# Independent indirect scatters into the expert-row buffer and the result buffer, with separate padding rows for each MoE tile

A Trainium2 kernel in Tile, reviewed for correctness before it was run.

## The reference

~~~python
import numpy as np
import jax
import jax.numpy as jnp
def _softmax(x, axis=-1):
    return jax.nn.softmax(x, axis=axis)
def _gelu(x):
    return jax.nn.gelu(x, approximate=True)
def _silu(x):
    return jax.nn.silu(x)
def _sigmoid(x):
    return jax.nn.sigmoid(x)
def _layernorm(x, axis=-1, eps=1e-05):
    m = jnp.mean(x, axis=axis, keepdims=True)
    v = jnp.var(x, axis=axis, keepdims=True)
    return (x - m) / jnp.sqrt(v + eps)
def _scatter_add(tgt, idx, src, axis=0):
    return tgt.at[idx].add(src)
def _segment_sum(src, seg, n):
    return jax.ops.segment_sum(src, seg, n)
kernel_name = 'mk_sandwich_d1_jaxref_r4_72d827'
def setup_inputs(seed: int=0):
    np.random.seed(seed)
    _w = jnp.asarray
    def _L0_attn_setup():
        import jax, jax.numpy as jnp
        import numpy as np
        D_MODEL = 256
        NUM_HEADS = 16
        D_H = D_MODEL // NUM_HEADS
        BATCH, SEQ = (4, 512)
        key = jax.random.key(seed)
        kx, kq, kk, kv, ko = jax.random.split(key, 5)
        sigma = (2.0 / (D_MODEL + D_MODEL)) ** 0.5
        def trunc(k):
            return jax.random.truncated_normal(k, -3.0, 3.0, (D_MODEL, D_MODEL), dtype=jnp.float32) * sigma
        return {'x': jax.random.normal(kx, (BATCH, SEQ, D_MODEL), dtype=jnp.float32), 'Wq': trunc(kq), 'Wk': trunc(kk), 'Wv': trunc(kv), 'Wo': trunc(ko)}
    _L0_attn_in = _L0_attn_setup()
    def _L0_ffn_setup():
        import jax, jax.numpy as jnp
        import numpy as np
        ALPHA = 1.702
        LIMIT = 7.0
        TOP_K = 2
        key = jax.random.key(seed)
        ks = jax.random.split(key, 4)
        B, S, H, E, I = (2, 256, 256, 8, 512)
        return {'hidden_states': jax.random.normal(ks[0], (B, S, H), jnp.float32), 'router_weight': jax.random.normal(ks[1], (E, H), jnp.float32), 'router_bias': jnp.zeros((E,), jnp.float32), 'gate_up_proj': jax.random.normal(ks[2], (E, H, 2 * I), jnp.float32) * 0.02, 'gate_up_bias': jnp.zeros((E, 2 * I), jnp.float32), 'down_proj': jax.random.normal(ks[3], (E, I, H), jnp.float32) * 0.02, 'down_bias': jnp.zeros((E, H), jnp.float32)}
    _L0_ffn_in = _L0_ffn_setup()
    _d = {'L0_attn_x': _L0_attn_in['x'], 'L0_attn_Wq': _L0_attn_in['Wq'], 'L0_attn_Wk': _L0_attn_in['Wk'], 'L0_attn_Wv': _L0_attn_in['Wv'], 'L0_attn_Wo': _L0_attn_in['Wo'], 'L0_ffn_router_weight': _L0_ffn_in['router_weight'], 'L0_ffn_router_bias': _L0_ffn_in['router_bias'], 'L0_ffn_gate_up_proj': _L0_ffn_in['gate_up_proj'], 'L0_ffn_gate_up_bias': _L0_ffn_in['gate_up_bias'], 'L0_ffn_down_proj': _L0_ffn_in['down_proj'], 'L0_ffn_down_bias': _L0_ffn_in['down_bias']}
    _x0 = _d['L0_attn_x']
    _d['L0_attn_x'] = jax.random.normal(jax.random.fold_in(jax.random.key(seed), 1), (8, 1024, 256), dtype=_x0.dtype)
    del _x0
    return _d
def reference(L0_attn_x, L0_attn_Wq, L0_attn_Wk, L0_attn_Wv, L0_attn_Wo, L0_ffn_router_weight, L0_ffn_router_bias, L0_ffn_gate_up_proj, L0_ffn_gate_up_bias, L0_ffn_down_proj, L0_ffn_down_bias):
    def _L0_attn_ref(x, Wq, Wk, Wv, Wo):
        import jax, jax.numpy as jnp
        import numpy as np
        D_MODEL = 256
        NUM_HEADS = 16
        D_H = D_MODEL // NUM_HEADS
        BATCH, SEQ = (4, 512)
        B, S, D = x.shape
        H, Dh = (NUM_HEADS, D_H)
        q = jnp.einsum('oi,bsi->bso', Wq, x)
        k = jnp.einsum('oi,bsi->bso', Wk, x)
        v = jnp.einsum('oi,bsi->bso', Wv, x)
        q = q.reshape(B, S, H, Dh).transpose(0, 2, 1, 3)
        k = k.reshape(B, S, H, Dh).transpose(0, 2, 1, 3)
        v = v.reshape(B, S, H, Dh).transpose(0, 2, 1, 3)
        scale = 1.0 / jnp.sqrt(jnp.asarray(Dh, dtype=x.dtype))
        score = jnp.einsum('bhnd,bhmd->bhnm', q, k) * scale
        causal = jnp.tril(jnp.ones((S, S), dtype=bool))
        score = jnp.where(causal, score, -jnp.inf)
        attn = jax.nn.softmax(score, axis=-1)
        out = jnp.einsum('bhnm,bhmd->bhnd', attn, v)
        out = out.transpose(0, 2, 1, 3).reshape(B, S, D)
        return jnp.einsum('oi,bsi->bso', Wo, out)
    def _L0_ffn_ref(hidden_states, router_weight, router_bias, gate_up_proj, gate_up_bias, down_proj, down_bias):
        import jax, jax.numpy as jnp
        import numpy as np
        ALPHA = 1.702
        LIMIT = 7.0
        TOP_K = 2
        B, S, H = hidden_states.shape
        E, _, two_I = gate_up_proj.shape
        I = two_I // 2
        flat = hidden_states.reshape(B * S, H)
        logits = flat @ router_weight.T + router_bias
        scores = jax.nn.softmax(logits, axis=-1)
        topk_w, topk_idx = jax.lax.top_k(scores, TOP_K)
        gu = jnp.einsum('th,ehn->ten', flat, gate_up_proj) + gate_up_bias
        gate = jnp.minimum(gu[..., :I], LIMIT)
        up = jnp.clip(gu[..., I:], -LIMIT, LIMIT)
        glu = gate * jax.nn.sigmoid(gate * ALPHA)
        act = (up + 1.0) * glu
        down = jnp.einsum('tei,eih->teh', act, down_proj) + down_bias
        gathered = jnp.take_along_axis(down, topk_idx[:, :, None], axis=1)
        out = (gathered * topk_w[:, :, None]).sum(axis=1)
        return out.reshape(B, S, H)
    x = L0_attn_x
    x = x + _layernorm(_L0_attn_ref(_layernorm(x, axis=-1), L0_attn_Wq, L0_attn_Wk, L0_attn_Wv, L0_attn_Wo), axis=-1)
    x = x + _layernorm(_L0_ffn_ref(_layernorm(x, axis=-1), L0_ffn_router_weight, L0_ffn_router_bias, L0_ffn_gate_up_proj, L0_ffn_gate_up_bias, L0_ffn_down_proj, L0_ffn_down_bias), axis=-1)
    return x
_drawn_inputs = setup_inputs
def setup_inputs(seed=0):
    import zlib
    import numpy as np
    out = dict(_drawn_inputs(seed))
    spreads = {'L0_ffn_router_bias': (0.0, 0.486),
     'L0_ffn_gate_up_bias': (0.0, 0.1),
     'L0_ffn_down_bias': (0.0, 0.1)}
    factors = {}
    for name, (base, spread) in spreads.items():
        noise = np.random.default_rng([zlib.crc32(name.encode()), seed]).standard_normal(out[name].shape)
        drawn = base * np.exp(spread * noise) if base else spread * noise
        out[name] = jnp.asarray(drawn.astype(out[name].dtype))
    for name, factor in factors.items():
        out[name] = (out[name] * factor).astype(out[name].dtype)
    return out
~~~

## The kernel before

This version passed the check below.

~~~python
import itertools
from collections import deque
from contextlib import ExitStack
import concourse.bass as bass
import concourse.tile as tile
from concourse import mybir
from concourse.bass import ds, ts
from concourse.masks import make_identity
from concourse._compat import with_exitstack
F32 = mybir.dt.float32
AF = mybir.ActivationFunctionType
ALU = mybir.AluOpType
AX = mybir.AxisListType
PSUM = bass.MemoryType.PSUM
P = 128
EPS = 1e-5
NEG = -3.0e38
ALPHA = 1.702
LIMIT = 7.0
def lockstep(*gens):
    live = list(gens)
    while live:
        for g in list(live):
            if next(g, "end") == "end":
                live.remove(g)
@with_exitstack
def attn_moe_kernel(
    ctx: ExitStack,
    tc: tile.TileContext,
    x: bass.AP,
    wq: bass.AP,
    wk: bass.AP,
    wv: bass.AP,
    wo: bass.AP,
    router_w: bass.AP,
    router_b: bass.AP,
    gate_up: bass.AP,
    gate_up_b: bass.AP,
    down: bass.AP,
    down_b: bass.AP,
    out: bass.AP,
):
    nc = tc.nc
    B, S, D = x.shape
    H = 16
    DH = D // H
    HS = 32
    HG = P // HS
    NG = H // HG
    VS = DH + 1
    KT = D // P
    NB = S // P
    QC = 512
    NC = S // QC
    E = router_w.shape[0]
    FF = down.shape[1]
    FT = FF // P
    TB = 512
    NT = B * S // TB
    NTB = TB // P
    I32 = mybir.dt.int32
    TOPK = 2
    TS = 256
    TN = TS // P
    R = B * S + TS
    ROWS = E * R + TS
    NTILES = (B * S * TOPK - E) // TS + E
    const = ctx.enter_context(tc.tile_pool(name="const", bufs=1))
    small = ctx.enter_context(tc.tile_pool(name="small", bufs=4))
    dram = ctx.enter_context(tc.tile_pool(name="dram", bufs=1, space=bass.MemoryType.DRAM))
    x1_dram = [
        dram.tile([P, NTB, D], F32, tag=f"x1d{t}", name=f"x1d{t}") for t in range(NT)
    ]
    xs_dram = dram.tile([ROWS, D + 1], F32, name="xsd")
    yt_dram = dram.tile([B * S * TOPK + TS, D], F32, name="ytd")
    bias_dram = dram.tile([E, P, 2 * FT + D], F32, name="biasd")
    x_t = x.rearrange("b (t n p) d -> (b t) p n d", p=P, n=NTB)
    out_t = out.rearrange("b (t n p) d -> (b t) p n d", p=P, n=NTB)
    ident = const.tile([P, P], F32, name="ident")
    make_identity(nc, ident)
    nhalf = const.tile([P, NTB], F32, name="nhalf")
    nc.gpsimd.memset(nhalf, -0.5)
    cmask = const.tile([P, QC], F32, name="cmask")
    nc.gpsimd.memset(cmask, 0.0)
    nc.gpsimd.affine_select(
        out=cmask[:, QC - P :], in_=cmask[:, QC - P :], compare_op=ALU.is_ge, fill=NEG,
        base=0, pattern=[[-1, P]], channel_multiplier=1,
    )
    lower = const.tile([P, NTB, E, E], F32, name="lower")
    nc.gpsimd.memset(lower, 1.0)
    nc.gpsimd.affine_select(
        out=lower, in_=lower, compare_op=ALU.is_gt, fill=0.0,
        base=0, pattern=[[0, NTB], [1, E], [-1, E]], channel_multiplier=0,
    )
    upper = const.tile([P, NTB, E, E], F32, name="upper")
    nc.gpsimd.memset(upper, 1.0)
    nc.gpsimd.affine_select(
        out=upper, in_=upper, compare_op=ALU.is_gt, fill=0.0,
        base=0, pattern=[[0, NTB], [-1, E], [1, E]], channel_multiplier=0,
    )
    before = const.tile([P, P], F32, name="before")
    nc.gpsimd.memset(before, 1.0)
    nc.gpsimd.affine_select(
        out=before, in_=before, compare_op=ALU.is_gt, fill=0.0,
        base=0, pattern=[[1, P]], channel_multiplier=-1,
    )
    ones = const.tile([P, P], F32, name="ones")
    nc.gpsimd.memset(ones, 1.0)
    region = const.tile([P, NTB, E], F32, name="region")
    nc.gpsimd.iota(
        region, pattern=[[0, NTB], [R, E]], base=0, channel_multiplier=0,
        allow_small_or_imprecise_dtypes=True,
    )
    zeros = const.tile([P, TN, D + 1], F32, name="zeros")
    nc.gpsimd.memset(zeros, 0.0)
    nc.gpsimd.iota(
        zeros[:, :, D], pattern=[[P, TN]], base=B * S * TOPK, channel_multiplier=1,
        allow_small_or_imprecise_dtypes=True,
    )
    place = const.tile([P, NTB], F32, name="place")
    nc.gpsimd.iota(
        place, pattern=[[TOPK, NTB]], base=0, channel_multiplier=TOPK * NTB,
        allow_small_or_imprecise_dtypes=True,
    )
    wT = {
        name: const.tile([P, KT, D], F32, name=f"w{name}T") for name in ("q", "k", "v", "o")
    }
    rwT = const.tile([P, KT, E], F32, name="rwT")
    rbias = const.tile([P, NTB, E], F32, name="rbias")
    slots = const.tile([P, NT, TOPK, NTB], I32, name="slots")
    chosen_w = const.tile([P, NT, TOPK, NTB], F32, name="chosen_w")
    count = const.tile([P, E], F32, name="count")
    nc.gpsimd.memset(count, 0.0)
    attn = ExitStack()
    xp = attn.enter_context(tc.tile_pool(name="xload", bufs=2))
    def load_x(b):
        xt = xp.tile([P, NB, D], F32, tag="x", name=f"x_{b}")
        for t in range(NB // NTB):
            nc.sync.dma_start(out=xt[:, ts(t, NTB), :], in_=x_t[b * (NB // NTB) + t])
        return xt
    xs = {0: load_x(0)}
    with tc.tile_pool(name="wprep", bufs=2) as wp, tc.tile_pool(
        name="wprep_ps", bufs=2, space=PSUM
    ) as wps:
        for name, w in (("q", wq), ("k", wk), ("v", wv), ("o", wo)):
            wr = wp.tile([P, KT, D], F32, tag="wr")
            nc.sync.dma_start(out=wr, in_=w.rearrange("(t p) i -> p t i", p=P))
            for kt in range(KT):
                ps = wps.tile([P, KT, P], F32, tag="wps")
                for ot in range(KT):
                    nc.tensor.transpose(ps[:, ot, :], wr[:, ot, ts(kt, P)], ident)
                psf = ps.rearrange("p t o -> p (t o)")
                if name == "q":
                    nc.scalar.activation(wT[name][:, kt, :], psf, AF.Copy, scale=DH**-0.5)
                else:
                    nc.vector.tensor_copy(wT[name][:, kt, :], psf)
        rwr = wp.tile([E, D], F32, tag="rwr")
        nc.sync.dma_start(out=rwr, in_=router_w)
        ps = wps.tile([P, KT, E], F32, tag="wps")
        for kt in range(KT):
            nc.tensor.transpose(ps[:, kt, :], rwr[:, ts(kt, P)], ident[:E, :E])
        nc.vector.tensor_copy(rwT, ps)
        gubr = wp.tile([E * 2 * FT, P], F32, tag="gubr")
        nc.sync.dma_start(out=gubr, in_=gate_up_b.rearrange("e (c p) -> (e c) p", p=P))
        ps = wps.tile([P, E * 2 * FT], F32, tag="wps")
        nc.tensor.transpose(ps, gubr, ident[: E * 2 * FT, : E * 2 * FT])
        bias = wp.tile([P, E, 2 * FT + D], F32, tag="bias")
        nc.vector.tensor_copy(bias[:, :, : 2 * FT], ps.rearrange("p (e c) -> p e c", e=E))
        nc.vector.tensor_scalar(
            bias[:, :, FT : 2 * FT], bias[:, :, FT : 2 * FT], 1.0, None, ALU.add
        )
        for e in range(E):
            nc.sync.dma_start(
                out=bias[:, e, 2 * FT :], in_=down_b[e].partition_broadcast(P)
            )
        nc.sync.dma_start(out=bias_dram.rearrange("e p c -> p e c"), in_=bias)
        for n in range(NTB):
            nc.sync.dma_start(out=rbias[:, n, :], in_=router_b.partition_broadcast(P))
    def ln_stats(src, nb):
        st = small.tile([P, NTB, 6], F32, tag="st", name="st")
        mv = small.tile([P, NTB, 2], F32, tag="mv", name="mv")
        for n in range(nb):
            nc.vector.bn_stats(st[:, n, :], src[:, n, :])
            nc.vector.bn_aggr(mv[:, n, :], st[:, n, :])
        ve = small.tile([P, NTB], F32, tag="ve", name="ve")
        nc.vector.tensor_scalar(
            ve[:, :nb], mv[:, :nb, 1:2].rearrange("p n c -> p (n c)"), EPS, None, ALU.add
        )
        rstd = small.tile([P, NTB], F32, tag="rstd", name="rstd")
        nc.gpsimd.tensor_tensor(rstd[:, :nb], ve[:, :nb], nhalf[:, :nb], ALU.pow)
        return mv, rstd
    def ln_apply(dst, src, mv, rstd, n):
        nc.vector.tensor_scalar(
            dst, src, mv[:, n, 0:1], rstd[:, n : n + 1], ALU.subtract, ALU.mult
        )
    with attn:
        ap1 = attn.enter_context(tc.tile_pool(name="attn1", bufs=1))
        ap2 = attn.enter_context(tc.tile_pool(name="attn2", bufs=2))
        ptp = attn.enter_context(tc.tile_pool(name="pt", bufs=3))
        ps_a = attn.enter_context(tc.tile_pool(name="ps_a", bufs=3, space=PSUM))
        ps_b = attn.enter_context(tc.tile_pool(name="ps_b", bufs=3, space=PSUM))
        ps_v = attn.enter_context(tc.tile_pool(name="ps_v", bufs=1, space=PSUM))
        ps_m = attn.enter_context(tc.tile_pool(name="ps_m", bufs=1, space=PSUM))
        NU = 3
        vps, qPs, kPs = [], [], []
        uns, xnTs = {}, {}
        for i in range(2):
            vp = ap1.tile([P, NB, H * VS + HS - VS], F32, name=f"vpad{i}")
            nc.gpsimd.memset(vp, 1.0)
            vps.append(vp)
        for i in range(NU):
            qPs.append(ap1.tile([P, S], F32, name=f"qP{i}"))
            kp = ap1.tile([P, S], F32, name=f"kP{i}")
            nc.gpsimd.memset(kp, 1.0)
            kPs.append(kp)
        def prep(b):
            xt = xs[b]
            xnT = ap1.tile([P, KT, S], F32, tag="xnT", name=f"xnT_{b}")
            xnTs[b] = xnT
            for t in range(NB // NTB):
                mv, rstd = ln_stats(xt[:, ts(t, NTB), :], NTB)
                yield
                xn = ap2.tile([P, NTB, D], F32, tag="xn", name=f"xn_{b}_{t}")
                for n in range(NTB):
                    ln_apply(xn[:, n, :], xt[:, t * NTB + n, :], mv, rstd, n)
                yield
                for kt in range(KT):
                    ps = ps_m.tile([P, NTB, P], F32, tag="m", name=f"xps_{b}_{t}_{kt}")
                    for n in range(NTB):
                        nc.tensor.transpose(ps[:, n, :], xn[:, n, ts(kt, P)], ident)
                    nc.scalar.copy(xnT[:, kt, ts(t, TB)], ps.rearrange("p n c -> p (n c)"))
                    yield
            for n2 in range(NB // 2):
                ps = ps_m.tile([P, 2, D], F32, tag="m", name=f"vps_{b}_{n2}")
                for k in range(2):
                    for kt in range(KT):
                        nc.tensor.matmul(
                            ps[:, k, :], lhsT=xnT[:, kt, ts(2 * n2 + k, P)], rhs=wT["v"][:, kt, :],
                            start=(kt == 0), stop=(kt == KT - 1),
                        )
                nc.scalar.copy(
                    vps[b % 2][:, ts(n2, 2), : H * VS].rearrange(
                        "p n (h c) -> p n h c", c=VS
                    )[:, :, :, :DH],
                    ps.rearrange("p n (h d) -> p n h d", d=DH),
                )
                yield
        def project(b):
            for g2 in range(NG // 2):
                for name in ("q", "k"):
                    un = ap1.tile([P, S], F32, tag=f"un{name}{g2}", name=f"un{name}_{b}_{g2}")
                    uns[b, g2, name] = un
                    for c in range(NC):
                        ps = ps_m.tile([P, QC], F32, tag="m", name=f"pj{name}_{b}_{g2}_{c}")
                        for kt in range(KT):
                            nc.tensor.matmul(
                                ps, lhsT=wT[name][:, kt, ts(g2, P)], rhs=xnTs[b][:, kt, ts(c, QC)],
                                start=(kt == 0), stop=(kt == KT - 1),
                            )
                        nc.scalar.copy(un[:, ts(c, QC)], ps)
                        yield
        def spread(u):
            b, g = divmod(u, NG)
            for name, dsts in (("q", qPs), ("k", kPs)):
                for hh in range(HG):
                    nc.sync.dma_start(
                        out=dsts[u % NU][ds(hh * HS, DH), :],
                        in_=uns[b, g // 2, name][ds((g % 2 * HG + hh) * DH, DH), :],
                    )
        A_TILES, B_TILES = [], []
        for c in reversed(range(NC)):
            i0, n = c * QC // P, QC // P
            A_TILES += [(i0 + i, cc, QC) for cc in range(c) for i in range(n)]
            A_TILES += [(i0 + i, c, (i + 1) * P) for i in reversed(range(n))]
            B_TILES += [(c, j, max(0, (j - i0) * P)) for j in range(i0 + n)]
        def maxima_tiles(u):
            b, g = divmod(u, NG)
            qP, kP = qPs[u % NU], kPs[u % NU]
            mx = ap2.tile([P, HG, NB, NC], F32, tag="mx", name=f"mx_{u}")
            nc.gpsimd.memset(mx, NEG)
            def rows(c):
                n = QC // P
                nm = ap2.tile([P, HG, n], F32, tag="nm", name=f"nm_{u}_{c}")
                nc.vector.tensor_reduce(nm, mx[:, :, ts(c, n), :], AX.X, ALU.max, negate=True)
                yield
                ps = ps_m.tile([HG * n, P], F32, tag="m", name=f"nmps_{u}_{c}")
                nc.tensor.transpose(ps, nm.rearrange("p h i -> p (h i)"), ident)
                nmT = ap2.tile([HG * n, P], F32, tag="nmT", name=f"nmT_{u}_{c}")
                nc.vector.tensor_copy(nmT, ps)
                for hh in range(HG):
                    nc.sync.dma_start(
                        out=qP[hh * HS + DH : hh * HS + DH + 1, ts(c, QC)].rearrange(
                            "o (i q) -> o i q", q=P
                        ),
                        in_=nmT[ts(hh, n), :],
                    )
                yield
            left = {c: sum(i * P // QC == c for i, _, _ in A_TILES) for c in range(NC)}
            def head(k, hh):
                i, c, w = A_TILES[k]
                r = ds(hh * HS, DH)
                ps = ps_a.tile([P, QC], F32, tag="a", name=f"sa_{u}_{k}_{hh}")
                nc.tensor.matmul(
                    ps[:, :w], lhsT=qP[r, ts(i, P)], rhs=kP[r, ds(c * QC, w)],
                    start=True, stop=True,
                )
                def reduce():
                    m = mx[:, hh, i, c : c + 1]
                    if c == i * P // QC:
                        nc.vector.tensor_tensor_reduce(
                            out=ps[:, :w], in0=ps[:, :w], in1=cmask[:, QC - w :],
                            scale=1.0, scalar=NEG, op0=ALU.add, op1=ALU.max, accum_out=m,
                        )
                    else:
                        nc.vector.tensor_reduce(m, ps[:, :w], AX.X, ALU.max)
                return reduce
            def done(k):
                c = A_TILES[k][0] * P // QC
                left[c] -= 1
                if not left[c]:
                    back.appendleft(rows(c))
            return head, done
        def values_tiles(u):
            b, g = divmod(u, NG)
            qP, kP, vp = qPs[u % NU], kPs[u % NU], vps[b % 2]
            state = {}
            def head(k, hh):
                c, j, off = B_TILES[k]
                if k not in state:
                    state[k] = ptp.tile([P, HG, QC], F32, tag="pT", name=f"pT_{u}_{k}")
                pT = state[k]
                r = ds(hh * HS, VS)
                ps = ps_b.tile([P, QC], F32, tag="b", name=f"sb_{u}_{k}_{hh}")
                nc.tensor.matmul(
                    ps[:, off:], lhsT=kP[r, ts(j, P)], rhs=qP[r, ds(c * QC + off, QC - off)],
                    start=True, stop=True,
                )
                def exps():
                    nc.scalar.activation(pT[:, hh, off:], ps[:, off:], AF.Exp)
                return exps
            def masked(k):
                c, j, off = B_TILES[k]
                if j * P >= c * QC:
                    d = state[k][:, :, off : off + P]
                    nc.gpsimd.affine_select(
                        out=d, in_=d, compare_op=ALU.is_ge, fill=0.0,
                        base=0, pattern=[[0, HG], [1, P]], channel_multiplier=-1,
                    )
            def weighted(k):
                c, j, off = B_TILES[k]
                last = j == (c + 1) * QC // P - 1
                if j == 0:
                    state["av"] = ps_v.tile([P, QC], F32, tag="v", name=f"av_{u}_{c}")
                av, pT = state["av"], state.pop(k)
                for hh in range(HG):
                    nc.tensor.matmul(
                        av[ds(hh * HS, HS), off:],
                        lhsT=vp[:, j, ds((g * HG + hh) * VS, HS)],
                        rhs=pT[:, hh, off:],
                        start=(j == 0), stop=last,
                    )
                if last:
                    avs = ap2.tile([P, QC], F32, tag="avs", name=f"avs_{u}_{c}")
                    nc.scalar.copy(avs, av)
                    back.appendleft(normalize(u, c, avs))
            return head, masked, weighted
        a_toks = {}
        def normalize(u, c, avs):
            b, g = divmod(u, NG)
            n = QC // P
            if (b, c) not in a_toks:
                a_toks[b, c] = ap2.tile([P, n, H, DH], F32, tag=f"atok{c}", name=f"atok_{b}_{c}")
            a = a_toks[b, c]
            ps = ps_m.tile([P, n, P], F32, tag="m", name=f"avt_{u}_{c}")
            for i in range(n):
                nc.tensor.transpose(ps[:, i, :], avs[:, ts(i, P)], ident)
            ph = ps.rearrange("p i (h r) -> p i h r", r=HS)
            rec = ap2.tile([P, n, HG], F32, tag="rec", name=f"rec_{u}_{c}")
            nc.vector.reciprocal(rec, ph[:, :, :, DH : DH + 1].rearrange("p i h o -> p i (h o)"))
            nc.vector.tensor_tensor(
                a[:, :, ts(g, HG), :], ph[:, :, :, :DH],
                rec.unsqueeze(3).to_broadcast([P, n, HG, DH]), ALU.mult,
            )
            if g == NG - 1:
                back.appendleft(finish(b, c))
            yield
        def finish(b, c):
            a = a_toks.pop((b, c)).rearrange("p n h d -> p n (h d)")
            aT = ap2.tile([P, KT, QC], F32, tag="aT", name=f"aT_{b}_{c}")
            for kt in range(KT):
                ps = ps_m.tile([P, NTB, P], F32, tag="m", name=f"aps_{b}_{c}_{kt}")
                for n in range(NTB):
                    nc.tensor.transpose(ps[:, n, :], a[:, n, ts(kt, P)], ident)
                nc.scalar.copy(aT[:, kt, :], ps.rearrange("p n q -> p (n q)"))
                yield
            y = ap2.tile([P, NTB, D], F32, tag="y", name=f"y_{b}_{c}")
            for n2 in range(NTB // 2):
                ps = ps_m.tile([P, 2, D], F32, tag="m", name=f"yps_{b}_{c}_{n2}")
                for k in range(2):
                    for kt in range(KT):
                        nc.tensor.matmul(
                            ps[:, k, :], lhsT=aT[:, kt, ts(n2 * 2 + k, P)], rhs=wT["o"][:, kt, :],
                            start=(kt == 0), stop=(kt == KT - 1),
                        )
                nc.scalar.copy(y[:, ts(n2, 2), :], ps)
                yield
            mv, rstd = ln_stats(y, NTB)
            yield
            for n in range(NTB):
                ln_apply(y[:, n, :], y[:, n, :], mv, rstd, n)
            nc.gpsimd.tensor_tensor(y, y, xs[b][:, ts(c, NTB), :], ALU.add)
            nc.sync.dma_start(out=x1_dram[b * NC + c], in_=y)
            back.appendleft(route(b * NC + c, y))
            yield
        def route(t, x1):
            mv, rstd = ln_stats(x1, NTB)
            yield
            xn = ap2.tile([P, NTB, D + 1], F32, tag="xn2", name=f"xn2_{t}")
            for n in range(NTB):
                ln_apply(xn[:, n, :D], x1[:, n, :], mv, rstd, n)
            yield
            xT = ap1.tile([P, KT, TB], F32, tag="xT", name=f"xT_{t}")
            for kt in range(KT):
                ps = ps_m.tile([P, NTB, P], F32, tag="m", name=f"x2ps_{t}_{kt}")
                for n in range(NTB):
                    nc.tensor.transpose(ps[:, n, :], xn[:, n, ts(kt, P)], ident)
                nc.scalar.copy(xT[:, kt, :], ps.rearrange("p n c -> p (n c)"))
                yield
            lps = ps_m.tile([P, NTB, E], F32, tag="m", name=f"lps_{t}")
            for n in range(NTB):
                for kt in range(KT):
                    nc.tensor.matmul(
                        lps[:, n, :], lhsT=xT[:, kt, ts(n, P)], rhs=rwT[:, kt, :],
                        start=(kt == 0), stop=(kt == KT - 1),
                    )
            lg = ap2.tile([P, NTB, E], F32, tag="lg", name=f"lg_{t}")
            nc.vector.tensor_tensor(lg, lps, rbias, ALU.add)
            mx = small.tile([P, NTB], F32, tag="lmx", name="lmx")
            nc.vector.tensor_reduce(mx, lg, AX.X, ALU.max)
            nc.vector.tensor_tensor(
                lg, lg, mx.unsqueeze(2).to_broadcast([P, NTB, E]), ALU.subtract
            )
            sc = ap2.tile([P, NTB, E], F32, tag="sc", name=f"sc_{t}")
            nc.scalar.activation(
                sc.rearrange("p n e -> p (n e)"), lg.rearrange("p n e -> p (n e)"), AF.Exp
            )
            yield
            sm = small.tile([P, NTB], F32, tag="lsm", name="lsm")
            nc.vector.tensor_reduce(sm, sc, AX.X, ALU.add)
            nc.vector.reciprocal(sm, sm)
            nc.vector.tensor_tensor(
                sc, sc, sm.unsqueeze(2).to_broadcast([P, NTB, E]), ALU.mult
            )
            rank = ap2.tile([P, NTB, E], F32, tag="rank", name=f"rank_{t}")
            s_j = sc.unsqueeze(2).to_broadcast([P, NTB, E, E])
            s_e = sc.unsqueeze(3).to_broadcast([P, NTB, E, E])
            gt = ap1.tile([P, NTB, E, E], F32, tag="gt", name=f"gt_{t}")
            ge = ap1.tile([P, NTB, E, E], F32, tag="ge", name=f"ge_{t}")
            nc.vector.tensor_tensor(gt, s_j, s_e, ALU.is_gt)
            nc.vector.tensor_tensor(ge, s_j, s_e, ALU.is_ge)
            nc.vector.tensor_tensor(gt, gt, upper, ALU.mult)
            nc.vector.tensor_tensor(ge, ge, lower, ALU.mult)
            nc.vector.tensor_tensor(ge, ge, gt, ALU.add)
            nc.vector.tensor_reduce(rank, ge, AX.X, ALU.add)
            yield
            is_r = ap2.tile([P, TOPK, NTB, E], F32, tag="is_r", name=f"is_r_{t}")
            chosen = ap2.tile([P, NTB, E], F32, tag="chosen", name=f"chosen_{t}")
            for r in range(TOPK):
                nc.vector.tensor_scalar(is_r[:, r], rank, float(r), None, ALU.is_equal)
            nc.vector.tensor_scalar(chosen, rank, float(TOPK), None, ALU.is_lt)
            cps = ps_m.tile([P, 2, NTB, E], F32, tag="m", name=f"cps_{t}")
            for k, m in enumerate((before, ones)):
                nc.tensor.matmul(
                    cps[:, k].rearrange("p n e -> p (n e)"), lhsT=m,
                    rhs=chosen.rearrange("p n e -> p (n e)"), start=True, stop=True,
                )
            slot = ap2.tile([P, NTB, E], F32, tag="slot", name=f"slot_{t}")
            nc.vector.tensor_tensor(slot, cps[:, 0], region, ALU.add)
            for n in range(NTB):
                nc.vector.tensor_tensor(slot[:, n, :], slot[:, n, :], count, ALU.add)
                nc.vector.tensor_tensor(count, count, cps[:, 1, n, :], ALU.add)
            yield
            for of, dst in ((slot, slots), (sc, chosen_w)):
                pick = ap2.tile([P, TOPK, NTB, E], F32, tag="pick", name=f"pick_{t}")
                nc.vector.tensor_tensor(
                    pick, is_r, of.unsqueeze(1).to_broadcast([P, TOPK, NTB, E]), ALU.mult
                )
                if dst is slots:
                    sf = ap2.tile([P, TOPK, NTB], F32, tag="sf", name=f"sf_{t}")
                    nc.vector.tensor_reduce(sf, pick, AX.X, ALU.add)
                    nc.vector.tensor_copy(slots[:, t], sf)
                else:
                    nc.vector.tensor_reduce(chosen_w[:, t], pick, AX.X, ALU.add)
            for r in range(TOPK):
                nc.vector.tensor_scalar(
                    xn[:, :, D], place, float(t * TB * TOPK + r), None, ALU.add
                )
                for n in range(NTB):
                    nc.gpsimd.indirect_dma_start(
                        out=xs_dram[:, :],
                        out_offset=bass.IndirectOffsetOnAxis(ap=slots[:, t, r, n : n + 1], axis=0),
                        in_=xn[:, n, :], in_offset=None,
                    )
                yield
        back = deque()
        def pump(n):
            while n and back:
                job = back[0]
                if next(job, "end") == "end":
                    back.remove(job)
                else:
                    n -= 1
        K = len(A_TILES)
        DELAY = 2
        for _ in itertools.chain(prep(0), project(0)):
            pass
        spread(0)
        second, late = None, deque()
        for u in range(B * NG + 1):
            first = None
            if u < B * NG:
                b, g = divmod(u, NG)
                if b + 1 < B:
                    if g == 2:
                        while back:
                            pump(1)
                        xs[b + 1] = load_x(b + 1)
                        back.append(prep(b + 1))
                    if g == 3:
                        while back:
                            pump(1)
                        back.append(project(b + 1))
                if g < NG - 1:
                    spread(u + 1)
                first = maxima_tiles(u)
            for k in range(K):
                for pair in range(2):
                    after = []
                    if first:
                        after += [first[0](k, 2 * pair + i) for i in range(2)]
                    if second:
                        after += [second[0](k, 2 * (1 - pair) + i) for i in range(2)]
                    for f in after:
                        f()
                if first:
                    first[1](k)
                if second:
                    second[1](k)
                    late.append((second[2], k))
                if len(late) > DELAY or (late and not second):
                    f, kk = late.popleft()
                    f(kk)
                pump(2 if back and len(back) > 2 else 1)
            if u < B * NG and g == NG - 1 and b + 1 < B:
                while back:
                    pump(1)
                spread(u + 1)
            second = values_tiles(u) if first else None
        while late:
            f, kk = late.popleft()
            f(kk)
        while back:
            pump(1)
    m1 = ctx.enter_context(tc.tile_pool(name="moe1", bufs=1))
    m2 = ctx.enter_context(tc.tile_pool(name="moe2", bufs=2))
    m3 = ctx.enter_context(tc.tile_pool(name="moe3", bufs=3))
    m4 = ctx.enter_context(tc.tile_pool(name="moe4", bufs=4))
    ps_gu = ctx.enter_context(tc.tile_pool(name="ps_gu", bufs=4, space=PSUM))
    ps_dn = ctx.enter_context(tc.tile_pool(name="ps_dn", bufs=2, space=PSUM))
    ps_x = ctx.enter_context(tc.tile_pool(name="ps_x", bufs=2, space=PSUM))
    cnt = m1.tile([P, E], I32, name="cnt")
    nc.vector.tensor_scalar(cnt, count, float(TS - 1), None, ALU.add)
    nc.vector.tensor_scalar(cnt, cnt, TS.bit_length() - 1, None, ALU.logical_shift_right)
    ntile = m1.tile([P, E], F32, name="ntile")
    nc.vector.tensor_copy(ntile, cnt)
    ends = m1.tile([P, E], F32, name="ends")
    nc.vector.tensor_copy(ends, ntile)
    for e in range(1, E):
        nc.vector.tensor_tensor(
            ends[:, e : e + 1], ends[:, e - 1 : e], ntile[:, e : e + 1], ALU.add
        )
    step = m1.tile([P, E], F32, name="step")
    nc.vector.tensor_scalar(step, ntile, float(-TS), float(R), ALU.mult, ALU.add)
    itile = m1.tile([P, NTILES, E], F32, name="itile")
    nc.gpsimd.iota(
        itile, pattern=[[1, NTILES], [0, E]], base=0, channel_multiplier=0,
        allow_small_or_imprecise_dtypes=True,
    )
    past = m1.tile([P, NTILES, E], F32, name="past")
    nc.vector.tensor_tensor(
        past, itile, ends.unsqueeze(1).to_broadcast([P, NTILES, E]), ALU.is_ge
    )
    tab = m1.tile([P, 2, NTILES], F32, name="tab")
    nc.vector.tensor_reduce(tab[:, 0], past, AX.X, ALU.add)
    nc.vector.tensor_scalar(tab[:, 0], tab[:, 0], float(E - 1), None, ALU.min)
    nc.vector.tensor_tensor(
        past, past, step.unsqueeze(1).to_broadcast([P, NTILES, E]), ALU.mult
    )
    nc.vector.tensor_reduce(tab[:, 1], past, AX.X, ALU.add)
    nc.vector.scalar_tensor_tensor(
        tab[:, 1], itile[:, :, 0], float(TS), tab[:, 1], ALU.mult, ALU.add
    )
    nc.vector.tensor_scalar(tab[:, 1], tab[:, 1], float(E * R), None, ALU.min)
    itab = m1.tile([P, 2, NTILES], I32, name="itab")
    nc.vector.tensor_copy(itab, tab)
    tail = m1.tile([P, E], F32, name="tail")
    nc.vector.tensor_tensor(tail, count, region[:, 0, :], ALU.add)
    itail = m1.tile([P, E], I32, name="itail")
    nc.vector.tensor_copy(itail, tail)
    def loaded(ap, most):
        return nc.values_load(
            ap, engines=[mybir.EngineType.SP], min_val=0, max_val=most,
            skip_runtime_bounds_check_because="tables made on the chip from counts of tokens",
        )
    def rows(dram_tile, at):
        return dram_tile[ds(at, TS), :].rearrange("(n p) d -> p n d", p=P)
    nc.sync.dma_start(out=rows(xs_dram, E * R), in_=zeros)
    for e in range(E):
        at = loaded(itail[0:1, e : e + 1], E * R)
        nc.sync.dma_start(out=rows(xs_dram, at), in_=zeros)
    def load_tile(i):
        e = loaded(itab[0:1, 0, i : i + 1], E - 1)
        at = loaded(itab[0:1, 1, i : i + 1], E * R)
        xs_sb = m4.tile([P, TN, D + 1], F32, tag="xs", name=f"xs_{i}")
        nc.sync.dma_start(out=xs_sb, in_=rows(xs_dram, at))
        wg = m3.tile([P, KT, 2 * FF], F32, tag="wg", name=f"wg_{i}")
        nc.sync.dma_start(
            out=wg, in_=gate_up[ds(e, 1), :, :].rearrange("o (t p) f -> p (o t) f", p=P)
        )
        bs = m4.tile([P, 2 * FT + D], F32, tag="bs", name=f"bs_{i}")
        nc.sync.dma_start(
            out=bs, in_=bias_dram[ds(e, 1), :, :].rearrange("o p c -> p (o c)")
        )
        wd = m4.tile([P, FT, D], F32, tag="wd", name=f"wd_{i}")
        nc.sync.dma_start(
            out=wd, in_=down[ds(e, 1), :, :].rearrange("o (t p) d -> p (o t) d", p=P)
        )
        return xs_sb, wg, bs, wd
    def turned(i, xs_sb):
        ps = ps_x.tile([P, KT, TS], F32, tag="x", name=f"xtps_{i}")
        for kt in range(KT):
            for n in range(TN):
                nc.tensor.transpose(ps[:, kt, ts(n, P)], xs_sb[:, n, ts(kt, P)], ident)
        xT = m2.tile([P, KT, TS], F32, tag="xsT", name=f"xsT_{i}")
        nc.scalar.copy(xT, ps)
        return xT
    def hidden(i, xT, wg, bs, act):
        for f in range(FT):
            ps = ps_gu.tile([P, 2, TS], F32, tag="gu", name=f"gu_{i}_{f}")
            for half in range(2):
                for kt in range(KT):
                    nc.tensor.matmul(
                        ps[:, half, :],
                        lhsT=wg[:, kt, ds(half * FF + f * P, P)],
                        rhs=xT[:, kt, :],
                        start=(kt == 0), stop=(kt == KT - 1),
                    )
            gt = m3.tile([P, TS], F32, tag="gate", name=f"gate_{i}_{f}")
            nc.vector.tensor_scalar(
                gt, ps[:, 0, :], bs[:, f : f + 1], LIMIT, ALU.add, ALU.min
            )
            sg = m3.tile([P, TS], F32, tag="sig", name=f"sig_{i}_{f}")
            nc.scalar.activation(sg, gt, AF.Sigmoid, scale=ALPHA)
            up = m3.tile([P, TS], F32, tag="up", name=f"up_{i}_{f}")
            nc.vector.tensor_scalar(
                up, ps[:, 1, :], bs[:, FT + f : FT + f + 1], LIMIT + 1.0, ALU.add, ALU.min
            )
            nc.gpsimd.tensor_tensor(sg, sg, gt, ALU.mult)
            nc.vector.scalar_tensor_tensor(
                act[:, f, :], up, 1.0 - LIMIT, sg, ALU.max, ALU.mult
            )
            yield
    def lower_half(i, act, wd, bs, xs_sb):
        ps = ps_dn.tile([P, TN, D], F32, tag="dn", name=f"dn_{i}")
        for n in range(TN):
            for f in range(FT):
                nc.tensor.matmul(
                    ps[:, n, :], lhsT=act[:, f, ts(n, P)], rhs=wd[:, f, :],
                    start=(f == 0), stop=(f == FT - 1),
                )
            yield
        y = m2.tile([P, TN, D], F32, tag="ys", name=f"ys_{i}")
        nc.vector.tensor_tensor(
            y, ps, bs[:, 2 * FT :].unsqueeze(1).to_broadcast([P, TN, D]), ALU.add
        )
        to = m2.tile([P, TN], I32, tag="to", name=f"to_{i}")
        nc.vector.tensor_copy(to, xs_sb[:, :, D])
        for n in range(TN):
            nc.gpsimd.indirect_dma_start(
                out=yt_dram[:, :],
                out_offset=bass.IndirectOffsetOnAxis(ap=to[:, n : n + 1], axis=0),
                in_=y[:, n, :], in_offset=None,
            )
        yield
    AHEAD = 2
    loads = {i: load_tile(i) for i in range(AHEAD)}
    xTs = {0: turned(0, loads[0][0])}
    behind = None
    for i in range(NTILES):
        if i + AHEAD < NTILES:
            loads[i + AHEAD] = load_tile(i + AHEAD)
        xs_sb, wg, bs, wd = loads.pop(i)
        act = m2.tile([P, FT, TS], F32, tag="act", name=f"act_{i}")
        streams = [hidden(i, xTs.pop(i), wg, bs, act)]
        if behind is not None:
            streams.append(behind)
        lockstep(*streams)
        if i + 1 < NTILES:
            xTs[i + 1] = turned(i + 1, loads[i + 1][0])
        behind = lower_half(i, act, wd, bs, xs_sb)
    lockstep(behind)
    def load_both(t):
        x1 = m3.tile([P, NTB, D], F32, tag="x1", name=f"x1_{t}")
        nc.sync.dma_start(out=x1, in_=x1_dram[t])
        yy = m3.tile([P, NTB, TOPK, D], F32, tag="yy", name=f"yy_{t}")
        nc.sync.dma_start(
            out=yy,
            in_=yt_dram[ds(t * TB * TOPK, TB * TOPK), :].rearrange(
                "(p n r) d -> p n r d", p=P, n=NTB
            ),
        )
        return x1, yy
    both = {t: load_both(t) for t in range(2)}
    for t in range(NT):
        if t + 2 < NT:
            both[t + 2] = load_both(t + 2)
        x1, yy = both.pop(t)
        acc = m2.tile([P, NTB, D], F32, tag="acc", name=f"acc_{t}")
        for n in range(NTB):
            nc.scalar.activation(
                acc[:, n, :], yy[:, n, 0, :], AF.Copy, scale=chosen_w[:, t, 0, n : n + 1]
            )
            nc.vector.scalar_tensor_tensor(
                acc[:, n, :], yy[:, n, 1, :], chosen_w[:, t, 1, n : n + 1], acc[:, n, :],
                ALU.mult, ALU.add,
            )
        mv, rstd = ln_stats(acc, NTB)
        for n in range(NTB):
            ln_apply(acc[:, n, :], acc[:, n, :], mv, rstd, n)
        o = m2.tile([P, NTB, D], F32, tag="o", name=f"o_{t}")
        nc.gpsimd.tensor_tensor(o, acc, x1, ALU.add)
        nc.sync.dma_start(out=out_t[t], in_=o)
_INS = [
    "L0_attn_x", "L0_attn_Wq", "L0_attn_Wk", "L0_attn_Wv", "L0_attn_Wo",
    "L0_ffn_router_weight", "L0_ffn_router_bias", "L0_ffn_gate_up_proj",
    "L0_ffn_gate_up_bias", "L0_ffn_down_proj", "L0_ffn_down_bias",
]
_OUTS = [((8, 1024, 256), "float32")]
def kernel(**inputs):
    import numpy as _np
    import concourse.bacc as _bacc
    import concourse.tile as _tile
    from concourse import mybir as _mybir
    from concourse.bass_utils import run_bass_kernel_spmd as _run
    nc = _bacc.Bacc("TRN2", target_bir_lowering=False, num_devices=1)
    arrays, args = {}, []
    for name in _INS:
        a = _np.ascontiguousarray(inputs[name])
        arrays[f"in_{name}_dram"] = a
        args.append(
            nc.dram_tensor(
                f"in_{name}_dram", a.shape, _mybir.dt.from_np(a.dtype), kind="ExternalInput"
            ).ap()
        )
    for i, (shape, dtype) in enumerate(_OUTS):
        dt = _mybir.dt.from_np(_np.dtype(dtype))
        args.append(nc.dram_tensor(f"out_{i}_dram", shape, dt, kind="ExternalOutput").ap())
    with _tile.TileContext(nc) as tc:
        attn_moe_kernel(tc, *args)
    r = _run(nc, [arrays], core_ids=[0])
    got = tuple(r.results[0][f"out_{i}_dram"] for i in range(len(_OUTS)))
    return got[0]
~~~

## The change

The indirect scatters into `xs_dram` and `yt_dram` each name the whole DRAM tensor as output, so the framework chains every scatter behind the previous one. The change declares the scatters of each buffer independent through a no-dependency group, because their index tables send them to different rows. To make that true of padding rows as well, `yt_dram` grows to one block of `TS` spare rows per tile, and padding markers are shifted by `i * TS` before they become row indices. The aim is to let several scatters be in flight at once.

~~~diff
--- before.py
+++ after.py
@@ -71,9 +71,9 @@
     x1_dram = [
         dram.tile([P, NTB, D], F32, tag=f"x1d{t}", name=f"x1d{t}") for t in range(NT)
     ]
     xs_dram = dram.tile([ROWS, D + 1], F32, name="xsd")
-    yt_dram = dram.tile([B * S * TOPK + TS, D], F32, name="ytd")
+    yt_dram = dram.tile([B * S * TOPK + NTILES * TS, D], F32, name="ytd")
     bias_dram = dram.tile([E, P, 2 * FT + D], F32, name="biasd")
     x_t = x.rearrange("b (t n p) d -> (b t) p n d", p=P, n=NTB)
     out_t = out.rearrange("b (t n p) d -> (b t) p n d", p=P, n=NTB)
     ident = const.tile([P, P], F32, name="ident")
@@ -175,8 +175,11 @@
             )
         nc.sync.dma_start(out=bias_dram.rearrange("e p c -> p e c"), in_=bias)
         for n in range(NTB):
             nc.sync.dma_start(out=rbias[:, n, :], in_=router_b.partition_broadcast(P))
+    def apart(put, group):
+        tc.declare_no_dep(put.ins, group=group, reason="scatters to different rows")
+        tc.add_to_no_dep_group(group, put.ins)
     def ln_stats(src, nb):
         st = small.tile([P, NTB, 6], F32, tag="st", name="st")
         mv = small.tile([P, NTB, 2], F32, tag="mv", name="mv")
         for n in range(nb):
@@ -495,13 +498,14 @@
                 nc.vector.tensor_scalar(
                     xn[:, :, D], place, float(t * TB * TOPK + r), None, ALU.add
                 )
                 for n in range(NTB):
-                    nc.gpsimd.indirect_dma_start(
+                    put = nc.gpsimd.indirect_dma_start(
                         out=xs_dram[:, :],
                         out_offset=bass.IndirectOffsetOnAxis(ap=slots[:, t, r, n : n + 1], axis=0),
                         in_=xn[:, n, :], in_offset=None,
                     )
+                    apart(put, "xs")
                 yield
         back = deque()
         def pump(n):
             while n and back:
@@ -683,15 +687,20 @@
         nc.vector.tensor_tensor(
             y, ps, bs[:, 2 * FT :].unsqueeze(1).to_broadcast([P, TN, D]), ALU.add
         )
         to = m2.tile([P, TN], I32, tag="to", name=f"to_{i}")
-        nc.vector.tensor_copy(to, xs_sb[:, :, D])
+        far = m2.tile([P, TN], F32, tag="far", name=f"far_{i}")
+        nc.vector.tensor_scalar(
+            far, xs_sb[:, :, D], float(B * S * TOPK), float(i * TS), ALU.is_ge, ALU.mult
+        )
+        nc.vector.tensor_tensor(to, far, xs_sb[:, :, D], ALU.add)
         for n in range(TN):
-            nc.gpsimd.indirect_dma_start(
+            put = nc.gpsimd.indirect_dma_start(
                 out=yt_dram[:, :],
                 out_offset=bass.IndirectOffsetOnAxis(ap=to[:, n : n + 1], axis=0),
                 in_=y[:, n, :], in_offset=None,
             )
+            apart(put, "yt")
         yield
     AHEAD = 2
     loads = {i: load_tile(i) for i in range(AHEAD)}
     xTs = {0: turned(0, loads[0][0])}
~~~

## The check

The check is the build for the chip, then a run in the instruction-level simulator with its race detector on. The run must end, and the outputs must be finite and agree with the reference within bounds. The ways it can end:

A. it passes
B. a data race: two accesses to the same memory (SBUF, PSUM or DRAM) that nothing orders, a PSUM bank conflict among them
C. a semaphore race: a wait that different increments can meet, or an increment or clear that is not ordered with a wait and can change what the wait sees
D. deadlock or hang: instructions wait on each other for ever, whether the build finds the cycle, the simulator stops, or the run times out
E. NaN or inf turns up in an output or on the way
F. wrong values: finite, but they differ from the reference by more than the check allows
G. a read of memory that was never written or still holds another tile's data, or an access out of bounds
H. the build refuses the kernel: no space, an operand or instruction that the hardware rules do not allow, or a check of the builder such as low-precision accumulation
I. the chip stops the program with an error

## The review, before the run

**Row disjointness in `xs_dram`.** A slot is `region` plus the running `count` plus the `before` matmul's exclusive prefix.
- `count` advances for each `n` by `cps[:, 1, n, :]`, on DVE and in order.
- `rank` breaks ties with `lower` and `upper`, so a token's two picks are different experts.
- Regions are R = 8192 + 256 = 8448 rows apart and hold at most 8192 tokens each.

No two scatters share a row, and no index repeats inside one scatter.

**Row disjointness in `yt_dram`, real rows.** The marker is `place + t*TB*TOPK + r`, which is 8p + 2n + 1024t + r. It takes each value 0..16383 exactly once. `is_ge` against 16384.0 is false for all of them, so `far` is 0 and the index is unchanged.

**Row disjointness in `yt_dram`, padding rows.** `zeros[:, :, D]` holds 16384 + 128n + p, which is 16384..16639.
- A tile reads at most 256 consecutive rows. Its padding comes from one zero block, so the markers are distinct within the tile.
- This holds for a partial last tile of an expert and for surplus tiles clamped to `E * R`.
- Across tiles, `float(i * TS)` shifts them by 256i, so the blocks do not meet.
- NTILES = 16376 // 256 + 8 = 71. The largest index is 16639 + 70·256 = 34559.
- The tensor has 16384 + 71·256 = 34560 rows, so the last index is the last row.

Without this shift, the unchained scatters would collide on the spare rows.

**Numerics.** All indices are below 2^24 and exact in fp32. `to` is I32 written from fp32 operands. The kernel already does that conversion on DVE with `tensor_scalar(cnt, count, ...)`.

**Reuse of scatter sources.** In `route`, `xn[:, :, D]` is rewritten for r = 1 while the r = 0 scatters may still be reading `xn`. That write-after-read edge is between DVE and a DMA. The DVE instruction is not in group "xs", so the edge stays. The same holds for `y`, `to` and `far` in `m2` (bufs=2): a slot's release depends on all its accessors, scatters included.

**Readers after the scatters.** This place deserves the least trust. The zero fills and `load_tile` read or write `xs_dram` from the SP queue, and `load_both` reads `yt_dram`. None of these joins a group, so each must wait for every scatter.
- Before the change, waiting for the last scatter was enough because of the chain. Now the four r = 1 scatters of the last token tile can be in flight together.
- In the Trainium skill, "DMA: Bandwidth & Descriptors" says that two DMAs on one queue are not ordered by the queue.
- If the dependency history kept only the newest whole-tensor writer, and a wait for that one proved nothing of the earlier ones, three scatters would be unordered with the zero fills. That would be a race.
- Each scatter first calls `declare_no_dep` on the group and then joins it. A group of named members points to removal of the internal edges only, with all members kept as writers for outsiders. The kernel text cannot prove this.

**Detector granularity.** Each scatter names `xs_dram[:, :]` or `yt_dram[:, :]` as output. If the detector used that pattern instead of the rows written, every unordered pair would be reported. An instruction-level run has the real indices, and with real rows there is no overlap.

**Semaphores.** Several software-generated DMAs can now be in flight. The same skill page warns about two DMAs sharing one semaphore. Tile generates all these waits, and the kernel already runs many independent `nc.sync` DMAs that way, for instance in `spread`.

**Checked and safe.**
- `load_both` reads only rows 0..16383 of `yt_dram`, all written.
- Rows of `xs_dram` read by tiles are still covered by scatters or zero fills.
- SBUF use grows only by `far`, two fp32 values per partition per buffer. No PSUM tile changes.
- `NTILES` is defined before `yt_dram` uses it.
- Removing edges adds no new slot wait, so no new deadlock appears.

Chances: A 0.65, B 0.21, C 0.03, D 0.02, E 0.01, F 0.02, G 0.02, H 0.03, I 0.01.

Forecast: A.

## The result

The version passed the check.

## An earlier try

An earlier version of this change failed with a data race:

~~~text
RaceCondition: Single-core race (core 0)
WRITE(ytd_80) without proper synchronization with prior op WRITE(ytd_80) that updates DMASW2_49 to 544, but this WRITE only waited on DMASW2_49 >= 528. Both are SDMA packets (numbered per (queue, engine) ring, over the whole run, in the order their producers registered them): prior is packet #266 on SWDGE queue 0 (qPoolDynamic) engine 0; current is packet #268 on SWDGE queue 0 (qPoolDynamic) engine 0: same ring (engine 0), but no packet from #266 up to (not including) #268 carries DMB or WB, and a bit on the later packet itself orders nothing before it. Remedy: DMB or WB on the earlier packet  [cut]
Prior Instruction I-23519 :  PL DMACopy wait:S[DVE_49]>=3930 out=[dt.float32@ytd_80_set:[[256, 16640], [1, 256]]] in=[dt.float32@ys_69_23513_set:[[512, 128], [1, 256]], dt.int32@to_69_23515_set:[[2, 128], [1, 1]], R[Pool_last_index_23517]] queue=qPoolDynamic mode=Copy oob_is_err=True cce_op=AluOpType.bypass single_packet=False ant_dge_precooked=False  update:S[DMASW2_49]+=16
[cut]
~~~

From that version to this one:

~~~diff
--- before.py
+++ after.py
@@ -72,7 +72,7 @@
         dram.tile([P, NTB, D], F32, tag=f"x1d{t}", name=f"x1d{t}") for t in range(NT)
     ]
     xs_dram = dram.tile([ROWS, D + 1], F32, name="xsd")
-    yt_dram = dram.tile([B * S * TOPK + TS, D], F32, name="ytd")
+    yt_dram = dram.tile([B * S * TOPK + NTILES * TS, D], F32, name="ytd")
     bias_dram = dram.tile([E, P, 2 * FT + D], F32, name="biasd")
     x_t = x.rearrange("b (t n p) d -> (b t) p n d", p=P, n=NTB)
     out_t = out.rearrange("b (t n p) d -> (b t) p n d", p=P, n=NTB)
@@ -688,7 +688,11 @@
             y, ps, bs[:, 2 * FT :].unsqueeze(1).to_broadcast([P, TN, D]), ALU.add
         )
         to = m2.tile([P, TN], I32, tag="to", name=f"to_{i}")
-        nc.vector.tensor_copy(to, xs_sb[:, :, D])
+        far = m2.tile([P, TN], F32, tag="far", name=f"far_{i}")
+        nc.vector.tensor_scalar(
+            far, xs_sb[:, :, D], float(B * S * TOPK), float(i * TS), ALU.is_ge, ALU.mult
+        )
+        nc.vector.tensor_tensor(to, far, xs_sb[:, :, D], ALU.add)
         for n in range(TN):
             put = nc.gpsimd.indirect_dma_start(
                 out=yt_dram[:, :],
~~~

## Why

**Scatters into `yt_dram`.** The call `apart(put, "yt")` takes away the dependency between the scatters. What keeps them safe now is that no two scatters that can be in flight together write the same row.

Real markers are `place + t*TB*TOPK + r`, which takes each value from 0 to 16383 once. `ALU.is_ge` against 16384.0 gives 0 for them, so their index is unchanged.

Padding markers are 16384 + j with j in 0..255. The instruction with `float(i * TS)` moves them to 16384 + 256i + j, so the block of tile i ends where the block of tile i + 1 begins. NTILES is 71, and the largest index is 16639 + 70·256 = 34559. That is the last of the 16384 + 71·256 = 34560 rows.

**What the earlier try decides.** The earlier version had the same `apart` calls, but no `far` and only `TS` spare rows. It failed on `WRITE(ytd_80)` against `WRITE(ytd_80)`. The later write "only waited on DMASW2_49 >= 528" where the earlier one brings it to 544, one increment of 16 more.

The prior instruction reads `ys_69`, and `name=f"ys_{i}"` makes that tile i = 69. The current instruction is cut. Markers within one tile are distinct, so by inference the partner belongs to tile 70, the only tile after 69.

Tiles two apart are, by inference, ordered another way. `y` has two slots (`m2`, `bufs=2`), and if they are taken in turn, tile i + 2 refills the slot of tile i after the scatters of tile i are done. Then the tiles that can collide are neighbours that both carry padding, and the surplus tiles clamped to `E * R` are all padding.

The cure changed the rows written, with the index step and the tensor size that this needs, and left the `apart` calls as they were; the report went away. So the detector judges an indirect scatter by the rows it writes, although the printed output pattern `[[256, 16640], [1, 256]]` names the whole tensor.

The collision was on rows that nobody reads: `load_both` stops at row 16383. It was a race that could not have changed the output.

**Scatters into `xs_dram`.** Each slot is region, running `count` and exclusive prefix added up, and the two picks of a token are different experts. The regions are 8448 rows apart and hold at most 8192 tokens, so all rows differ.

**Sources of the scatters.** For r = 1 the DVE rewrites `xn[:, :, D]`, which the r = 0 scatters read. The DVE instruction is in no group, so that edge remains.

**Readers outside the groups.** `load_tile` and `load_both` join no group. The pass shows that their reads were ordered after the scatters whose rows they take. It does not show how the dependency tracker keeps several unordered writers for one reader.

**Small slips that would break it (not run).**
- `ALU.is_gt` in place of `ALU.is_ge` would leave marker 16384 unshifted, so neighbouring padded tiles would share that row.
- `float(i * P)` would make neighbouring blocks overlap by half.
- The shift without the larger tensor would send tile 1, if padded, to row 16640 of a 16640-row tensor. The printed DMA has `oob_is_err=True`.

**Not settled.** How many rows of tiles 69 and 70 were padding, and whether the unchained scatters save any time, is not shown.

## On a chip

By the Trainium skill, "DMA: Bandwidth & Descriptors", two DMAs on one queue are not ordered in their writes and a destination row repeated within one DMA keeps one writer's data, so on a chip the rows that are read later must be distinct too. Rows of `xs_dram` are 257 fp32 values, 1028 bytes, by the code; whether writes to neighbouring rows of that length in flight together leave each other's bytes alone is left to a run on a chip, and nothing shown measures it.

## The review in hindsight

The review was right, and the deciding step was the row count for padding: shift 256i, largest index 34559, 34560 rows. Its sentence "Without this shift, the unchained scatters would collide on the spare rows" is what the earlier try shows. Its reasoning on "Detector granularity" is also borne out: real rows decide.

One step is flawed. It says that, if the dependency history kept only the newest whole-tensor writer, "three scatters would be unordered with the zero fills. That would be a race." The zero fill of expert e starts at `itail`, which is region plus `count`; every scattered slot of expert e lies below that, and the next region starts at least `TS` rows above it, which is the length of the fill. The fill at `E * R` lies beyond all regions. So zero fills and scatters share no row, and a detector that goes by rows would report nothing there. The pair that needs the ordering is the scatters and the reads in `load_tile`, which take the scattered rows themselves. The computation of `tail` shows this before any run.

The reserve of 0.21 on B was fair. The handling of readers outside the group rests on `declare_no_dep` and `add_to_no_dep_group`, whose code is not printed, and the review said so.

## What to carry to other kernels

When a change declares indirect writes to one tensor independent, list every index they can take, padding and surplus work included, and show that the sets are disjoint between all writers that can be in flight together. Rows that nobody reads count too: the earlier try was refused although the shared rows never reach the output. When markers are shifted to make rows distinct, check the comparison at its boundary value and the largest index against the tensor's size.
